# Cross-attention: split value products over row and column tiles, with a new head order from scores to output blocks

A Trainium2 kernel in raw Bass, reviewed for correctness before it was run.

## The reference

~~~python
import numpy as np
import jax
import jax.numpy as jnp
def _softmax(x, axis=-1):
    return jax.nn.softmax(x, axis=axis)
def _gelu(x):
    return jax.nn.gelu(x, approximate=True)
def _silu(x):
    return jax.nn.silu(x)
def _sigmoid(x):
    return jax.nn.sigmoid(x)
def _layernorm(x, axis=-1, eps=1e-05):
    m = jnp.mean(x, axis=axis, keepdims=True)
    v = jnp.var(x, axis=axis, keepdims=True)
    return (x - m) / jnp.sqrt(v + eps)
def _scatter_add(tgt, idx, src, axis=0):
    return tgt.at[idx].add(src)
def _segment_sum(src, seg, n):
    return jax.ops.segment_sum(src, seg, n)
kernel_name = 'mk_decoder_preln_d1_seqx_r8_3b52e6'
def setup_inputs(seed: int=0):
    np.random.seed(seed)
    _w = jnp.asarray
    def _rec_inputs():
        import jax
        import jax.numpy as jnp
        _rk = jax.random.key(seed)
        x = -0.0002928 + 1 * jax.random.normal(jax.random.fold_in(_rk, 1), (16, 64, 256), jnp.float32)
        _lenS = 64 - jax.random.randint(jax.random.fold_in(_rk, 7), (16,), 0, max(1, 64 // 4) + 1, jnp.int32)
        _lenS2 = 64 - jax.random.randint(jax.random.fold_in(_rk, 8), (16,), 0, max(1, 64 // 4) + 1, jnp.int32)
        _ctx_512P = jax.random.normal(jax.random.fold_in(_rk, 11), (16, 16, 64), jnp.float32)
        _ctx_512c = jax.random.dirichlet(jax.random.fold_in(_rk, 511), 0.3 * jnp.ones((16,), jnp.float32), (16, 64))
        _ctx_512t = jnp.einsum('bsk,bkd->bsd', _ctx_512c, _ctx_512P)
        _ctx_512t = _ctx_512t * jax.lax.rsqrt(jnp.mean(jnp.square(_ctx_512t)) + 1e-12) * 0.953939
        ctx_512 = 0.000227908 + 0.99994 * (_ctx_512t + 0.3 * jax.random.normal(jax.random.fold_in(_rk, 611), (16, 64, 64), jnp.float32))
        return (x, ctx_512)
    x, ctx_512 = _rec_inputs()
    def _L0_attn_setup():
        import jax, jax.numpy as jnp
        import numpy as np
        BLOCK = 32
        NUM_HEADS = 16
        HEAD_DIM = 128
        FP4_GRID = jnp.array([0.0, 0.5, 1.0, 1.5, 2.0, 3.0, 4.0, 6.0], dtype=jnp.float32)
        def quantize_to_mxfp4(w, block_size=BLOCK):
            D, F = w.shape
            blocks = w.reshape(D // block_size, block_size, F)
            amax = jnp.max(jnp.abs(blocks), axis=1)
            e = jnp.floor(jnp.log2(jnp.maximum(amax, 1e-12) / 6.0))
            scale = jnp.exp2(e)
            v = blocks / scale[:, None, :]
            idx = jnp.argmin(jnp.abs(jnp.abs(v)[..., None] - FP4_GRID), axis=-1)
            codes = jnp.sign(v) * FP4_GRID[idx]
            return (codes.reshape(D, F).astype(jnp.float32), scale.astype(jnp.float32))
        def _mxfp4_matmul(x, codes, scales, block_size=BLOCK):
            w = codes * jnp.repeat(scales, block_size, axis=0)
            return x @ w
        key = jax.random.key(seed)
        ks = jax.random.split(key, 9)
        B, S, D = (2, 256, 256)
        feat = NUM_HEADS * HEAD_DIM
        x = jax.random.normal(ks[0], (B, S, D), dtype=jnp.float32)
        def make_w(k, din, dout):
            w = jax.random.normal(k, (din, dout), dtype=jnp.float32) * (1.0 / np.sqrt(din))
            return quantize_to_mxfp4(w, BLOCK)
        wq_codes, wq_scales = make_w(ks[1], D, feat)
        wk_codes, wk_scales = make_w(ks[2], D, feat)
        wv_codes, wv_scales = make_w(ks[3], D, feat)
        wo_codes, wo_scales = make_w(ks[4], feat, D)
        bq = jnp.zeros((feat,), jnp.float32)
        bk = jnp.zeros((feat,), jnp.float32)
        bv = jnp.zeros((feat,), jnp.float32)
        bo = jnp.zeros((D,), jnp.float32)
        return {'x': x, 'wq_codes': wq_codes, 'wq_scales': wq_scales, 'bq': bq, 'wk_codes': wk_codes, 'wk_scales': wk_scales, 'bk': bk, 'wv_codes': wv_codes, 'wv_scales': wv_scales, 'bv': bv, 'wo_codes': wo_codes, 'wo_scales': wo_scales, 'bo': bo}
    _L0_attn_all = _L0_attn_setup()
    _L0_attn_in = {k: v for k, v in _L0_attn_all.items() if k in ('wq_codes', 'wq_scales', 'bq', 'wk_codes', 'wk_scales', 'bk', 'wv_codes', 'wv_scales', 'bv', 'wo_codes', 'wo_scales', 'bo')}
    del _L0_attn_all
    def _L0_xattn_setup():
        import jax, jax.numpy as jnp
        import numpy as np
        B, S, L = (2, 128, 128)
        DIM_Q, H, K, D_C, D_CQ, R = (256, 16, 128, 64, 192, 64)
        def _rope_tables(length, dim):
            inv = 1.0 / 10000.0 ** (jnp.arange(0, dim, 2, dtype=jnp.float32) / dim)
            f = jnp.arange(length, dtype=jnp.float32)[:, None] * inv[None, :]
            sin = jnp.repeat(jnp.sin(f), 2, axis=-1)
            cos = jnp.repeat(jnp.cos(f), 2, axis=-1)
            return (sin, cos)
        def _rotate_half(x):
            half = x.shape[-1] // 2
            return jnp.concatenate([-x[..., half:], x[..., :half]], axis=-1)
        def _apply_rope(x, sin, cos):
            return x * cos + _rotate_half(x) * sin
        key = jax.random.key(seed)
        ks = jax.random.split(key, 8)
        return {'hidden_q': jax.random.normal(ks[0], (B, S, DIM_Q), jnp.float32), 'kv_c': jax.random.normal(ks[1], (B, L, D_C), jnp.float32), 'Wq': jax.random.normal(ks[2], (H * K, DIM_Q), jnp.float32) / np.sqrt(DIM_Q).astype(np.float32), 'w_kc_q': jax.random.normal(ks[3], (H, K, D_CQ), jnp.float32) / np.sqrt(K).astype(np.float32), 'w_kc_kv': jax.random.normal(ks[4], (H, K, D_C), jnp.float32) / np.sqrt(K).astype(np.float32), 'W_qr': jax.random.normal(ks[5], (H, D_CQ, R), jnp.float32) / np.float32(np.sqrt(D_CQ) * np.sqrt(R)), 'W_kr': jax.random.normal(ks[6], (H, D_C, R), jnp.float32) / np.sqrt(D_C).astype(np.float32), 'Wo': jax.random.normal(ks[7], (DIM_Q, H * K), jnp.float32) / np.sqrt(H * K).astype(np.float32)}
    _L0_xattn_all = _L0_xattn_setup()
    _L0_xattn_in = {k: v for k, v in _L0_xattn_all.items() if k in ('Wq', 'w_kc_q', 'w_kc_kv', 'W_qr', 'W_kr', 'Wo')}
    del _L0_xattn_all
    def _L0_ffn_setup():
        import jax, jax.numpy as jnp
        import numpy as np
        DIM = 256
        INTER = 176
        E = 16
        TOPK = 4
        G = 4
        TOPK_G = 2
        N_SHARED = 2
        SHARED_INTER = N_SHARED * INTER
        ROUTE_SCALE = 1.0
        def _moe_forward(x, Wg, W1, W3, W2, Ws1, Ws3, Ws2):
            B, S, D = x.shape
            xt = x.reshape(-1, D)
            T = xt.shape[0]
            scores = jax.nn.softmax(xt @ Wg.T, axis=-1)
            sg = scores.reshape(T, G, E // G)
            group_scores = sg.max(axis=-1)
            gidx = jax.lax.top_k(group_scores, TOPK_G)[1]
            gmask = jax.nn.one_hot(gidx, G, dtype=jnp.float32).sum(axis=1) > 0
            masked = jnp.where(gmask[:, :, None], sg, -jnp.inf).reshape(T, E)
            topi = jax.lax.top_k(masked, TOPK)[1]
            weights = jnp.take_along_axis(scores, topi, axis=1) * ROUTE_SCALE
            combine = jnp.zeros((T, E), xt.dtype).at[jnp.arange(T)[:, None], topi].add(weights)
            h = jax.nn.silu(jnp.einsum('td,eid->eti', xt, W1)) * jnp.einsum('td,eid->eti', xt, W3)
            expert_out = jnp.einsum('eti,edi->etd', h, W2)
            y = jnp.einsum('etd,te->td', expert_out, combine)
            z = jax.nn.silu(xt @ Ws1.T) * (xt @ Ws3.T) @ Ws2.T
            return (y + z).reshape(B, S, D)
        key = jax.random.key(seed)
        ks = jax.random.split(key, 8)
        s = 0.02
        x = jax.random.normal(ks[0], (1, 256, DIM), dtype=jnp.float32)
        Wg = jax.random.normal(ks[1], (E, DIM), dtype=jnp.float32) * s
        W1 = jax.random.normal(ks[2], (E, INTER, DIM), dtype=jnp.float32) * s
        W3 = jax.random.normal(ks[3], (E, INTER, DIM), dtype=jnp.float32) * s
        W2 = jax.random.normal(ks[4], (E, DIM, INTER), dtype=jnp.float32) * s
        Ws1 = jax.random.normal(ks[5], (SHARED_INTER, DIM), dtype=jnp.float32) * s
        Ws3 = jax.random.normal(ks[6], (SHARED_INTER, DIM), dtype=jnp.float32) * s
        Ws2 = jax.random.normal(ks[7], (DIM, SHARED_INTER), dtype=jnp.float32) * s
        return {'x': x, 'Wg': Wg, 'W1': W1, 'W3': W3, 'W2': W2, 'Ws1': Ws1, 'Ws3': Ws3, 'Ws2': Ws2}
    _L0_ffn_all = _L0_ffn_setup()
    _L0_ffn_in = {k: v for k, v in _L0_ffn_all.items() if k in ('Wg', 'W1', 'W3', 'W2', 'Ws1', 'Ws3', 'Ws2')}
    del _L0_ffn_all
    return {'x': x, 'ctx_512': ctx_512, 'L0_attn_wq_codes': _L0_attn_in['wq_codes'], 'L0_attn_wq_scales': _L0_attn_in['wq_scales'], 'L0_attn_bq': _L0_attn_in['bq'], 'L0_attn_wk_codes': _L0_attn_in['wk_codes'], 'L0_attn_wk_scales': _L0_attn_in['wk_scales'], 'L0_attn_bk': _L0_attn_in['bk'], 'L0_attn_wv_codes': _L0_attn_in['wv_codes'], 'L0_attn_wv_scales': _L0_attn_in['wv_scales'], 'L0_attn_bv': _L0_attn_in['bv'], 'L0_attn_wo_codes': _L0_attn_in['wo_codes'], 'L0_attn_wo_scales': _L0_attn_in['wo_scales'], 'L0_attn_bo': _L0_attn_in['bo'], 'L0_xattn_Wq': _L0_xattn_in['Wq'], 'L0_xattn_w_kc_q': _L0_xattn_in['w_kc_q'], 'L0_xattn_w_kc_kv': _L0_xattn_in['w_kc_kv'], 'L0_xattn_W_qr': _L0_xattn_in['W_qr'], 'L0_xattn_W_kr': _L0_xattn_in['W_kr'], 'L0_xattn_Wo': _L0_xattn_in['Wo'], 'L0_ffn_Wg': _L0_ffn_in['Wg'], 'L0_ffn_W1': _L0_ffn_in['W1'], 'L0_ffn_W3': _L0_ffn_in['W3'], 'L0_ffn_W2': _L0_ffn_in['W2'], 'L0_ffn_Ws1': _L0_ffn_in['Ws1'], 'L0_ffn_Ws3': _L0_ffn_in['Ws3'], 'L0_ffn_Ws2': _L0_ffn_in['Ws2']}
def reference(x, ctx_512, L0_attn_wq_codes, L0_attn_wq_scales, L0_attn_bq, L0_attn_wk_codes, L0_attn_wk_scales, L0_attn_bk, L0_attn_wv_codes, L0_attn_wv_scales, L0_attn_bv, L0_attn_wo_codes, L0_attn_wo_scales, L0_attn_bo, L0_xattn_Wq, L0_xattn_w_kc_q, L0_xattn_w_kc_kv, L0_xattn_W_qr, L0_xattn_W_kr, L0_xattn_Wo, L0_ffn_Wg, L0_ffn_W1, L0_ffn_W3, L0_ffn_W2, L0_ffn_Ws1, L0_ffn_Ws3, L0_ffn_Ws2):
    import jax
    import jax.numpy as jnp
    def _L0_attn_ref(x, wq_codes, wq_scales, bq, wk_codes, wk_scales, bk, wv_codes, wv_scales, bv, wo_codes, wo_scales, bo):
        import jax, jax.numpy as jnp
        import numpy as np
        BLOCK = 32
        NUM_HEADS = 16
        HEAD_DIM = 128
        FP4_GRID = jnp.array([0.0, 0.5, 1.0, 1.5, 2.0, 3.0, 4.0, 6.0], dtype=jnp.float32)
        def quantize_to_mxfp4(w, block_size=BLOCK):
            D, F = w.shape
            blocks = w.reshape(D // block_size, block_size, F)
            amax = jnp.max(jnp.abs(blocks), axis=1)
            e = jnp.floor(jnp.log2(jnp.maximum(amax, 1e-12) / 6.0))
            scale = jnp.exp2(e)
            v = blocks / scale[:, None, :]
            idx = jnp.argmin(jnp.abs(jnp.abs(v)[..., None] - FP4_GRID), axis=-1)
            codes = jnp.sign(v) * FP4_GRID[idx]
            return (codes.reshape(D, F).astype(jnp.float32), scale.astype(jnp.float32))
        def _mxfp4_matmul(x, codes, scales, block_size=BLOCK):
            w = codes * jnp.repeat(scales, block_size, axis=0)
            return x @ w
        B, S, D = x.shape
        q = _mxfp4_matmul(x, wq_codes, wq_scales) + bq
        k = _mxfp4_matmul(x, wk_codes, wk_scales) + bk
        v = _mxfp4_matmul(x, wv_codes, wv_scales) + bv
        q = q.reshape(B, S, NUM_HEADS, HEAD_DIM)
        k = k.reshape(B, S, NUM_HEADS, HEAD_DIM)
        v = v.reshape(B, S, NUM_HEADS, HEAD_DIM)
        scores = jnp.einsum('bqhd,bkhd->bhqk', q, k) / jnp.sqrt(jnp.float32(HEAD_DIM))
        attn = jax.nn.softmax(scores, axis=-1)
        out = jnp.einsum('bhqk,bkhd->bqhd', attn, v).reshape(B, S, NUM_HEADS * HEAD_DIM)
        return _mxfp4_matmul(out, wo_codes, wo_scales) + bo
    def _L0_xattn_ref(hidden_q, kv_c, Wq, w_kc_q, w_kc_kv, W_qr, W_kr, Wo):
        import jax, jax.numpy as jnp
        import numpy as np
        B, S, L = (2, 128, 128)
        DIM_Q, H, K, D_C, D_CQ, R = (256, 16, 128, 64, 192, 64)
        def _rope_tables(length, dim):
            inv = 1.0 / 10000.0 ** (jnp.arange(0, dim, 2, dtype=jnp.float32) / dim)
            f = jnp.arange(length, dtype=jnp.float32)[:, None] * inv[None, :]
            sin = jnp.repeat(jnp.sin(f), 2, axis=-1)
            cos = jnp.repeat(jnp.cos(f), 2, axis=-1)
            return (sin, cos)
        def _rotate_half(x):
            half = x.shape[-1] // 2
            return jnp.concatenate([-x[..., half:], x[..., :half]], axis=-1)
        def _apply_rope(x, sin, cos):
            return x * cos + _rotate_half(x) * sin
        Bv, Sv, _ = hidden_q.shape
        _, Lv, _ = kv_c.shape
        q_hk = (hidden_q @ Wq.T).reshape(Bv, Sv, H, K)
        q_big = jnp.einsum('bshk,hkq->bshq', q_hk, w_kc_q)
        sin_q, cos_q = _rope_tables(Sv, D_CQ)
        q_big = _apply_rope(q_big, sin_q[None, :, None, :], cos_q[None, :, None, :])
        sin_k, cos_k = _rope_tables(Lv, D_C)
        kv_r = _apply_rope(kv_c, sin_k[None], cos_k[None])
        q_r = jnp.einsum('bshq,hqr->bhsr', q_big, W_qr)
        k_r = jnp.einsum('bld,hdr->bhlr', kv_r, W_kr)
        scores = jnp.einsum('bhsr,bhlr->bhsl', q_r, k_r)
        attn = jax.nn.softmax(scores, axis=-1)
        ctx_c = jnp.einsum('bhsl,bld->bhsd', attn, kv_r)
        ctx_lat = jnp.einsum('bhsd,hkd->bhsk', ctx_c, w_kc_kv)
        ctx = ctx_lat.transpose(0, 2, 1, 3).reshape(Bv, Sv, H * K)
        return ctx @ Wo.T
    def _L0_ffn_ref(x, Wg, W1, W3, W2, Ws1, Ws3, Ws2):
        import jax, jax.numpy as jnp
        import numpy as np
        DIM = 256
        INTER = 176
        E = 16
        TOPK = 4
        G = 4
        TOPK_G = 2
        N_SHARED = 2
        SHARED_INTER = N_SHARED * INTER
        ROUTE_SCALE = 1.0
        def _moe_forward(x, Wg, W1, W3, W2, Ws1, Ws3, Ws2):
            B, S, D = x.shape
            xt = x.reshape(-1, D)
            T = xt.shape[0]
            scores = jax.nn.softmax(xt @ Wg.T, axis=-1)
            sg = scores.reshape(T, G, E // G)
            group_scores = sg.max(axis=-1)
            gidx = jax.lax.top_k(group_scores, TOPK_G)[1]
            gmask = jax.nn.one_hot(gidx, G, dtype=jnp.float32).sum(axis=1) > 0
            masked = jnp.where(gmask[:, :, None], sg, -jnp.inf).reshape(T, E)
            topi = jax.lax.top_k(masked, TOPK)[1]
            weights = jnp.take_along_axis(scores, topi, axis=1) * ROUTE_SCALE
            combine = jnp.zeros((T, E), xt.dtype).at[jnp.arange(T)[:, None], topi].add(weights)
            h = jax.nn.silu(jnp.einsum('td,eid->eti', xt, W1)) * jnp.einsum('td,eid->eti', xt, W3)
            expert_out = jnp.einsum('eti,edi->etd', h, W2)
            y = jnp.einsum('etd,te->td', expert_out, combine)
            z = jax.nn.silu(xt @ Ws1.T) * (xt @ Ws3.T) @ Ws2.T
            return (y + z).reshape(B, S, D)
        return _moe_forward(x, Wg, W1, W3, W2, Ws1, Ws3, Ws2)
    x = x + _L0_attn_ref(_layernorm(x, axis=-1), L0_attn_wq_codes, L0_attn_wq_scales, L0_attn_bq, L0_attn_wk_codes, L0_attn_wk_scales, L0_attn_bk, L0_attn_wv_codes, L0_attn_wv_scales, L0_attn_bv, L0_attn_wo_codes, L0_attn_wo_scales, L0_attn_bo)
    x = x + _L0_xattn_ref(_layernorm(x, axis=-1), ctx_512, L0_xattn_Wq, L0_xattn_w_kc_q, L0_xattn_w_kc_kv, L0_xattn_W_qr, L0_xattn_W_kr, L0_xattn_Wo)
    x = x + _L0_ffn_ref(_layernorm(x, axis=-1), L0_ffn_Wg, L0_ffn_W1, L0_ffn_W3, L0_ffn_W2, L0_ffn_Ws1, L0_ffn_Ws3, L0_ffn_Ws2)
    return x
_drawn_inputs = setup_inputs
def setup_inputs(seed=0):
    import zlib
    import numpy as np
    out = dict(_drawn_inputs(seed))
    spreads = {'L0_attn_bq': (0.0, 0.659),
     'L0_attn_bk': (0.0, 0.8),
     'L0_attn_bv': (0.0, 0.1),
     'L0_attn_bo': (0.0, 0.1)}
    factors = {'L0_ffn_Wg': 8.0,
     'L0_ffn_W1': 8.0,
     'L0_ffn_W3': 8.0,
     'L0_ffn_W2': 8.0,
     'L0_ffn_Ws1': 3.087,
     'L0_ffn_Ws3': 3.028,
     'L0_ffn_Ws2': 3.03}
    for name, (base, spread) in spreads.items():
        noise = np.random.default_rng([zlib.crc32(name.encode()), seed]).standard_normal(out[name].shape)
        drawn = base * np.exp(spread * noise) if base else spread * noise
        out[name] = jnp.asarray(drawn.astype(out[name].dtype))
    for name, factor in factors.items():
        out[name] = (out[name] * factor).astype(out[name].dtype)
    return out
~~~

## The kernel before

This version passed the check below.

Parts that the change does not touch are left out, as marked.

~~~python
from contextlib import ExitStack
import concourse.bass as bass
from concourse import mybir
F = mybir.dt.float32
R = mybir.dt.float32r
ALU = mybir.AluOpType
ACT = mybir.ActivationFunctionType
AX = mybir.AxisListType.X
NT = 8
NH = 16
NU = 18
INV_SQRT_D = 128.0 ** -0.5
NE = 16
NB = 47
NF = NE
NL = NB - NF
NX = 10
AHEAD = 6
CAP = 1024
SPARE = NE * CAP
ROW = 258
EW_E = 2432
EXPERT_AT = (0, 4, 5, 12, 13, 1, 15, 9, 10, 3, 2, 14, 11, 8, 6, 7)
EARLY = 5
BEFORE = 9
BY_POOL = (2, 3)
GROUPS = ((0, 3), (3, 3), (6, 2))
BY_TANH = 8
DIRECT = 4
RINGED = (6, 2)
BLOCKS_OF = [min(NF + 4 * t + 3, NB - DIRECT) for t in range(NT)]
STORES = 5
MIDDLE_TO = 16
# ... lines 34 to 207 left out
ORDER = list(stage_order())
# ... lines 209 to 264 left out
def program(nc, x, codes, scl, woc, wos, bq, bk, bv, bo, tabs, cks, plan, empty, kvc, wqr, wkr, kckv, wot,
            wqx, kcq, wg, w13, w2, ex, out):
    with ExitStack() as ctx:
        def sem(name):
            return ctx.enter_context(nc.semaphore(name))
# ... lines 270 to 314 left out
        MF = ofs[0]
# ... lines 316 to 319 left out
        W = at("W", R1, [128, 2, 3, 2048], R)
# ... lines 321 to 328 left out
        places = [R1]
        def beside(name, shape, dt=F):
            size = 4
            for d in shape[1:]:
# ... lines 333 to 342 left out
        def corner(k):
            def take(name, shape, dt=F):
                size = 4
                for d in shape[1:]:
# ... lines 347 to 361 left out
        EW = at("EW", E0, [128, NE * EW_E], R)
# ... lines 363 to 389 left out
        V = at("V", R3 + 16384, [128, 4, 512])
        Pb = at("Pb", R3 + 24576, [128, 16, 64])
        PT = [at(f"PT{i}", R3 + 32768 + 2048 * i, [128, 512]) for i in range(2)]
# ... lines 393 to 397 left out
        PX = at("PX", R3 + 36864, [128, 2, 8, 64])
        CT = at("CT", R3 + 40960, [128, 8, 128])
# ... lines 400 to 403 left out
        ring = [kv_at]
        def turn_by_turn(name, n, shape, dt=F):
            size = 4 * shape[1]
            ring[0] += n * size
# ... lines 408 to 422 left out
        rows_of = nc.dram_tensor("rows_of_experts", (SPARE + 128, ROW), F).ap()
        parts_of = nc.dram_tensor("parts_of_tokens", (4 * 1024, 256), F).ap()
# ... lines 425 to 428 left out
        psum = nc.alloc_psum_tensor("psum", [128, 4096], F)
# ... lines 430 to 459 left out
        s_gate, s_route, s_rexp, s_pad = sem("gate"), sem("route"), sem("route_exp"), sem("pad")
        s_less, s_top, s_cum = sem("route_less"), sem("route_top"), sem("choices_before")
        s_copies, s_disp, s_meta, s_pos, s_table = (sem(n) for n in ("copies", "dispatch", "meta", "positions",
                                                                     "table"))
        s_rows, s_ex_hi, s_ex_pool, s_ex_dve = sem("row_numbers"), sem("ex_hi"), sem("ex_by_pool"), sem("ex_by_dve")
        s_bsl, s_bx_hi, s_bt_hi, s_one = (sem(n) for n in ("bsilu", "bx_hi", "bt_hi", "one"))
        s_sum4 = sem("sum4")
        s_sl, s_sl2, s_gt_hi, s_y = sem("silu"), sem("silu2"), sem("gt_hi"), sem("y")
        def wqk(hq, h):
            return (s_wqk_pool, 1 + h) if hq == 0 else (s_wqk_dve, 1) if hq == 1 else (s_wqk_pool, hq + 3)
        def wv(hq):
            return (s_wv_dve, 1) if hq == 0 else (s_wv_pool, hq)
        def wo_(hq):
            return s_wo_pool, hq + 1
        def wide(hq, k):
            return 3 * hq + k + 2
        def sm_of(t):
            return sm2 if t in (4, 6) else sm
        def by_bank(t):
            return [b3(t[:, 512 * n:512 * n + 512], 64) for n in range(2)]
        def by_side(t):
            sides = t[:, :].rearrange("p (h a k) -> p a h k", a=2, h=8)
            return [sides[:, n] for n in range(2)]
        def by_batch(ap):
            return ap.rearrange("p (h b s) -> p b h s", b=2, s=64)
        def values_of(c, i):
            banks = ps.two("pv", c, i)
            if banks == (2, 3):
                both = psum[:, 1024:2048].rearrange("p (b c) -> p b c", c=512)[:, :, 0:256]
                return [((slice(None), slice(0, 2)), both.rearrange("p b (h s) -> p b h s", s=64))]
            return [((slice(None), n), b3(ps.ap[b][:, 0:256], 64)) for n, b in enumerate(banks)]
        def tensor_program():
            te = Engine(nc.tensor)
            pe = nc.tensor
            ring = [0, 1, 4, 5]
            def free(b):
                if b >= 6:
                    te.wait_ge(s_x2, 8)
                te.wait_ge(ps.drained[b], ps.turn[b])
                if b in ps.lent:
                    te.wait_ge(*ps.lent.pop(b))
            def take(*name, steps=1):
                b = ring.pop(0)
                ring.append(b)
# ... lines 504 to 541 left out
            def scores(c):
# ... lines 543 to 546 left out
                for n in range(2):
                    te.wait_ge(ps.drained[2 + n], sides[n][1])
                for i in range(4):
                    n = i // 2
# ... lines 551 to 702 left out
            def cross_scores(t):
                g, i = divmod(t, 4)
                te.wait_ge(*ps.emptied("lat", g, 7))
                te.wait_ge(*ps.emptied("kv", 3))
                sides = [ps.place(2 + n, "cs", t, n) for n in range(2)]
                for n in range(2):
                    te.wait_ge(ps.drained[2 + n], sides[n][1])
                for hp in range(8):
                    for q in range(2):
                        for odd in range(2):
                            r, o = slice(64 * odd, 64 * odd + 64), 128 * i + 64 * q
                            mm = pe.matmul(sides[odd][0][64 * q:64 * q + 64, 64 * hp:64 * hp + 64],
                                           qP[g][r, hp, o:o + 64], kv1[r, 2 * t + q, r], start=True, stop=True)
                            if hp == 7 and q == 1:
                                mm.then_inc(ps.full[2 + odd], 1)
            def cross_turn(t):
                for n in range(2):
                    b, ap = take("ct", t, n)
                    te.wait_ge(s_cp, 2 * t + 2)
                    for k in range(4):
                        mm = pe.transpose(ap[:, 128 * k:128 * k + 128],
                                          sm_of(t)[:, 512 * n + 128 * k:512 * n + 128 * k + 128], ident[:, :])
                    mm.then_inc(ps.full[b], 1)
            def cross_values(t):
                for q in range(2):
                    b, ap = take("cv", t, q)
                    te.wait_ge(*ps.emptied("ct", t, 0))
                    te.wait_ge(*ps.emptied("ct", t, 1))
                    pe.matmul(ap, kv2[:, 2 * t + q, :], PX[:, q, :, :].rearrange("p h s -> p (h s)"),
                              start=True, stop=True).then_inc(ps.full[b], 1)
            def cross_out(t):
                b, ap = take("co", t)
                te.wait_ge(*ps.emptied("cv", t, 0))
                te.wait_ge(*ps.emptied("cv", t, 1))
                te.wait_ge(*ps.emptied("fb", 3))
                for hp in range(8):
                    mm = pe.matmul(ap[:, 0:256], CT[:, hp, :], Fb[:, hp, :], start=(hp == 0), stop=(hp == 7))
                mm.then_inc(ps.full[b], 1)
            def logits(n):
                t0, some = GROUPS[n]
                b, ap = take("lg", n)
                te.wait_ge(s_gate, 2)
                for t in range(t0, t0 + some):
                    te.wait_ge(*ps.emptied("xT", 2, t))
                    k = 0
                    for kt in range(2):
                        for w, xp in ((wgh, xTh), (wgh, xTl), (wgl, xTh)):
                            mm = pe.matmul(ap[:, 16 * (t - t0):16 * (t - t0) + 16], xp[:, kt, 128 * t:128 * t + 128],
                                           w[:, kt, 0:16], start=(k == 0), stop=(k == 5))
                            k += 1
                mm.then_inc(ps.full[b], 1)
# ... lines 754 to 785 left out
            def rank(n):
# ... lines 787 to 793 left out
                pe.matmul(dst, one[:, :].to_broadcast([128, 128]),
                          cum[:, t0:t0 + some, :].rearrange("p t e -> p (t e)"), start=False,
                          stop=True).then_inc(ps.full[b], 1)
            def table(part):
                if part == 0:
# ... lines 799 to 857 left out
            def block_down(b):
# ... lines 859 to 866 left out
                pe.matmul(ap[:, 0:256], hi[:, 128:256], piece(b, 2176, 256), start=False,
                          stop=True).then_inc(ps.full[6 + b % 2], 1)
            def direct(k):
                b = NB - DIRECT + k
# ... lines 871 to 898 left out
        def scalar_program():
# ... lines 900 to 905 left out
            def norm_turn(s, t):
# ... lines 907 to 911 left out
                act(xTh[:, :, 128 * t:128 * t + 128], b3(ps.of("xT", s, t)[:, 0:256], 128),
                    ACT.Copy).then_inc(s_xT_hi, 1)
            def qk(c, h):
                i = 4 * (c % 4) + h
# ... lines 916 to 925 left out
            def v_out(c, i):
                if i % 2 == 0:
                    sc_.wait_ge(*ps.filled("v", c, i))
                    if c > 0:
                        sc_.wait_ge(*ps.filled("pv", c - 1, i))
                    act(V[:, i, :], ps.of("v", c, i), ACT.Copy).then_inc(ps.drain("v", c, i), 1)
            def exp(c):
                for n in range(2):
                    sc_.wait_ge(*ps.emptied("s", c, n))
                    part_ = by_bank(sm)[n]
                    act(part_, part_, ACT.Exp, scale=INV_SQRT_D).then_inc(s_exp, 1)
            def turn(c, i):
                sc_.wait_ge(*ps.filled("turn", c, i))
# ... lines 939 to 945 left out
                act(dst[0:64, :, 0:4:2, :], src[0:64], ACT.Copy)
                act(dst[64:128, :, 1:4:2, :], src[64:128], ACT.Copy).then_inc(ps.drain("turn", c, i), 1)
            def parts(c, i):
                sc_.wait_ge(*ps.filled("pv", c, i))
# ... lines 950 to 953 left out
            def context_turn():
                for q in range(4):
                    sc_.wait_ge(*ps.filled("kv", q))
                    act(kv1[:, 4 * q:4 * q + 4, :], b3(ps.of("kv", q), 128),
                        ACT.Copy).then_inc(ps.drain("kv", q), 1)
            def query_key_blocks():
                sc_.wait_ge(s_wv_pool, 3)
                for pair in range(2):
                    for odd in range(2):
                        sc_.wait_ge(*ps.filled("mb", 2 * pair + odd))
                        act(Mb[:, 2 * pair:2 * pair + 2, odd, :, :].rearrange("p q k c -> p q (k c)"),
                            b3(ps.of("mb", 2 * pair + odd), 256), ACT.Copy).then_inc(ps.drain("mb", 2 * pair + odd), 1)
            def out_blocks():
                for q in range(4):
                    sc_.wait_ge(*ps.filled("fb", q))
                    act(Fb[:, 2 * q:2 * q + 2, :], b3(ps.of("fb", q), 256), ACT.Copy).then_inc(ps.drain("fb", q), 1)
            def query_weights(m):
                for h in (2 * m, 2 * m + 1):
                    sc_.wait_ge(*ps.filled("aw", h))
                    sc_.wait_ge(*ps.filled("v", 7, 3))
                    act(Ah[:, :, :, 96 * h:96 * h + 96],
                        ps.of("aw", h)[:, 0:384].rearrange("p (k a d) -> p k a d", k=2, a=2),
                        ACT.Copy).then_inc(s_aw_hi, 1)
            def latents_end(g, q):
                for hp in (2 * q, 2 * q + 1):
                    sc_.wait_ge(*ps.filled("lat", g, hp))
                    if g == 0:
                        sc_.wait_ge(*ps.filled("s", 7, 1))
                    else:
                        sc_.wait_ge(*ps.filled("aw", 15))
                    act(qP[g][:, hp, :], ps.of("lat", g, hp), ACT.Copy).then_inc(ps.drain("lat", g, hp), 1)
            def cross_exp(t):
                for n in range(2):
                    sc_.wait_ge(*ps.emptied("cs", t, n))
                    part_ = by_side(sm_of(t))[n]
                    act(part_, part_, ACT.Exp, scale=1.0).then_inc(s_exp, 1)
            def cross_turn(t):
                for n in range(2):
                    sc_.wait_ge(*ps.filled("ct", t, n))
                    if t == 0:
                        sc_.wait_ge(s_outs, 32)
                    else:
                        sc_.wait_ge(*ps.filled("cv", t - 1, 1))
                    act(PX[:, :, 4 * n:4 * n + 4, :], ps.of("ct", t, n).rearrange("p (h b s) -> p b h s", b=2, s=64),
                        ACT.Copy).then_inc(ps.drain("ct", t, n), 1)
            def cross_values(t):
                for q in range(2):
                    sc_.wait_ge(*ps.filled("cv", t, q))
                    if t > 0:
                        sc_.wait_ge(*ps.filled("co", t - 1))
                    act(CT[:, :, 64 * q:64 * q + 64], b3(ps.of("cv", t, q), 64),
                        ACT.Copy).then_inc(ps.drain("cv", t, q), 1)
            def route(n, part):
                if part == 0:
                    some = GROUPS[n][1]
                    sc_.wait_ge(*ps.emptied("lg", n))
                    part_ = work[n > 0].ex_l[:, 0:some, :]
                    act(part_, part_, ACT.Exp).then_inc(s_rexp, 1)
            def split13():
                sc_.wait_ge(d_shared, 16)
                sc_.wait_ge(s_outs, 32)
                act(w13h[:, :, :], w13r[:, :, :], ACT.Copy).then_inc(s_w13_hi, 1)
            def split2():
                sc_.wait_ge(d_shared, 32)
                act(w2h[:, :, :], w2r[:, :, :], ACT.Copy).then_inc(s_w2_hi, 1)
            def copies(t):
                sc_.wait_ge(*ps.emptied("lat", 1, 7))
                sc_.wait_ge(s_xh, 17 + t)
                if t >= 4:
                    sc_.wait_ge(d_scat[t - 4], 64)
                act(xe[:, t % 4, :, 0:256], xh[:, t % 4, :].unsqueeze(1).to_broadcast([128, 4, 256]),
                    ACT.Copy).then_inc(s_copies, 1)
            def expert_in(i):
                if i >= BEFORE:
# ... lines 1028 to 1033 left out
            def expert(i):
                o = EW_E * EXPERT_AT[i]
                sc_.wait_ge(d_ex[i], 16)
                act(EW[:, o:o + 1216], exr[i][:, :], ACT.Copy).then_inc(s_ex_hi, 1)
            def hidden(t):
                for u in range(2):
# ... lines 1040 to 1042 left out
                    act(sl[t % 2][:, u, :], ps.of("h", t, u)[:, 0:176], ACT.Tanh if t < BY_TANH else ACT.Silu,
                        scale=0.5 if t < BY_TANH else 1.0).then_inc(s_sl, 1)
            def turn_hidden(t):
                sc_.wait_ge(*ps.filled("gt", t))
                if t >= 2:
                    sc_.wait_ge(*ps.filled("y", t - 2))
                act(gTh[t % 2][:, :], ps.of("gt", t)[:, 0:384], ACT.Copy).then_inc(s_gt_hi, 1)
            def block_turn(b):
                sc_.wait_ge(*ps.filled("bx", b))
                if b >= 2:
                    sc_.wait_ge(*ps.filled("bh", b - 2))
                act(xgh[b % 2][:, :], ps.of("bx", b)[:, 0:256], ACT.Copy).then_inc(s_bx_hi, 1)
            def block_hidden(b):
                sc_.wait_ge(*ps.filled("bh", b))
                if b >= 2:
                    sc_.wait_ge(*ps.emptied("bh", b - 2))
                act(bsl[b % 2][:, :], ps.of("bh", b)[:, 0:176], ACT.Silu).then_inc(s_bsl, 1)
            def block_back(b):
                sc_.wait_ge(*ps.filled("bt", b))
                if b >= 2:
                    sc_.wait_ge(*ps.filled("by", b - 2))
                act(bth[b % 2][:, :], ps.of("bt", b)[:, 0:256], ACT.Copy).then_inc(s_bt_hi, 1)
            def block_down(b):
                sc_.wait_ge(*ps.filled("by", b))
# ... lines 1067 to 1080 left out
        def vector_program():
# ... lines 1082 to 1084 left out
            def norm(s, tiles):
# ... lines 1086 to 1097 left out
                for t in tiles:
                    ve.wait_ge(s_mv, k + t)
                    ve.wait_ge(s_half, 2)
                    tt_(bst[:, t % 4, 7:8], bst[:, t % 4, 7:8], eps[:, :], ALU.add).then_inc(s_var, 1)
            def center(s, tiles):
                k = 8 * s + 1
# ... lines 1104 to 1115 left out
            def norm_turn(s, t):
                ve.wait_ge(s_xT_hi, 8 * s + t + 1)
                tt_(xTl[:, :, 128 * t:128 * t + 128], b3(ps.of("xT", s, t)[:, 0:256], 128),
                    f32(xTh[:, :, 128 * t:128 * t + 128]), ALU.subtract).then_inc(ps.drain("xT", s, t), 1)
            nc.vector.memset(sclB[:, 0:2, :, 0:256], 0.0).then_inc(s_clean, 1)
            def scales(hq, k, piece=None):
# ... lines 1122 to 1141 left out
                ve.wait_ge(d_raw[0][1], 16)
                ve.wait_ge(s_scl, wide(0, 1))
                tt_(W[:, :, 2:3, 0:512], raw[0][:, 2:3, :, :].rearrange("p m k c -> p k m c"),
                    sclB[:, 2:3, :, :].rearrange("p m k c -> p k m c"), ALU.mult).then_inc(s_wv_dve, 1)
            def qk(c, h):
                if h == 3:
                    i = 4 * (c % 4) + h
                    ve.wait_ge(d_cst, 48)
                    if c > 0:
                        ve.wait_ge(*ps.filled("s", c - 1, 1))
                    ve.wait_ge(*ps.filled("qk", c, h, 1))
                    ts_(kT[:, h, :], ps.of("qk", c, h, 1), bks[:, i:i + 1], None,
                        ALU.add).then_inc(ps.drain("qk", c, h, 1), 1)
            def v_out(c, i):
                if i % 2 == 1:
                    ve.wait_ge(*ps.filled("v", c, i))
                    if c > 0:
                        ve.wait_ge(*ps.filled("pv", c - 1, i))
                    copy(V[:, i, :], ps.of("v", c, i)).then_inc(ps.drain("v", c, i), 1)
            def less_max(k, to, *name):
                for n in range(2):
                    s3, m3 = b3(ps.of(*name, n), 64), to[n]
                    m = mx[:, 8 * n:8 * n + 8]
                    ve.wait_ge(*ps.filled(*name, n))
                    red(m, s3, AX, ALU.max).then_inc(s_mx, 1)
                    ve.wait_ge(s_mx, k + n + 1)
                    tt_(m3, s3, m.unsqueeze(2).to_broadcast([128, 8, 64]),
                        ALU.subtract).then_inc(ps.drain(*name, n), 1)
            def scores(c):
                if c > 0:
                    ve.wait_ge(s_pb, 2 * c)
                less_max(2 * c, by_bank(sm), "s", c)
            def inverse_sums(k, n, of):
                g = slice(8 * n, 8 * n + 8)
                ve.wait_ge(s_exp, k + n + 1)
                red(sums[:, g], of[n], AX, ALU.add).then_inc(s_sum, 1)
                ve.wait_ge(s_sum, k + n + 1)
                nc.vector.reciprocal(rs[:, g], sums[:, g]).then_inc(s_rs, 1)
                ve.wait_ge(s_rs, k + n + 1)
            def probs(c):
                m3 = b3(sm[:, :], 64)
                for n in range(2):
                    inverse_sums(2 * c, n, by_bank(sm))
                    g = slice(8 * n, 8 * n + 8)
                    if c > 0:
                        ve.wait_ge(*ps.filled("turn", c - 1, 3))
                    tt_(Pb[:, g, :], m3[:, g, :], rs[:, g].unsqueeze(2).to_broadcast([128, 8, 64]),
                        ALU.mult).then_inc(s_pb, 1)
            def parts(c, i):
                ve.wait_ge(s_ot_hi, 4 * c + i + 1)
                for of, src in values_of(c, i):
                    op = tt_(by_batch(OTl[i % 2][:, :])[of], src, by_batch(f32(OTh[i % 2][:, :]))[of], ALU.subtract)
                op.then_inc(ps.drain("pv", c, i), 1)
            def bias():
                ve.wait_ge(d_cst, 48)
                ve.wait_ge(d_tab, 32)
                copy(bv2[:, :, 0], bvs[:, :]).then_inc(s_bv, 1)
                ve.wait_ge(s_bv, 1)
                tt_(bv2[:, :, 1], bvs[:, :], f32(bv2[:, :, 0]), ALU.subtract).then_inc(s_bv, 1)
                ve.wait_ge(*ps.filled("bias"))
                ve.wait_ge(s_kv2, 2)
                copy(bias_rows[0], ps.of("bias")[0:2, 0:128])
                copy(bias_rows[1], ps.of("bias")[0:2, 128:256]).then_inc(ps.drain("bias"), 1)
            def bias_row():
                ve.wait_ge(*ps.filled("bias_row"))
                stt(out=rowb[:, :], in0=ps.of("bias_row")[:, 0:256], scalar=-2.0, in1=rowb[:, :], op0=ALU.mult,
                    op1=ALU.add).then_inc(ps.drain("bias_row"), 1)
            def rows(g):
                ve.wait_ge(s_outs, 16 * g + 16)
                ve.wait_ge(s_xb, 1)
                for i in range(4):
                    tt_(xs[:, 4 * g + i, :], ps.ap[6 + i // 2][:, 256 * (i % 2):256 * (i % 2) + 256],
                        xs[:, 4 * g + i, :], ALU.add).then_inc(s_x2, 1)
            def query_weights(m):
                for h in (2 * m, 2 * m + 1):
                    ve.wait_ge(s_aw_hi, h + 1)
                    tt_(Al[:, :, :, 96 * h:96 * h + 96],
                        ps.of("aw", h)[:, 0:384].rearrange("p (k a d) -> p k a d", k=2, a=2),
                        f32(Ah[:, :, :, 96 * h:96 * h + 96]), ALU.subtract).then_inc(ps.drain("aw", h), 1)
            def rotate(g, j):
                k = 12 * g + j
# ... lines 1223 to 1242 left out
                if g == 0:
# ... lines 1244 to 1246 left out
                    else:
                        ve.wait_ge(*ps.filled(*quad_before(k)))
                    tt_(rp[k % 6][:, 1, :], tt[2][:, :], tt[3][:, :], ALU.add).then_inc(s_rp_hi, 1)
            def gate():
                ve.wait_ge(d_fw, 48)
                copy(wgh[:, :, :], wgr[:, :, :]).then_inc(s_gate, 1)
                ve.wait_ge(s_gate, 1)
                tt_(wgl[:, :, :], wgr[:, :, :], f32(wgh[:, :, :]), ALU.subtract).then_inc(s_gate, 1)
            def cross_scores(t):
                if t == 0:
                    ve.wait_ge(s_pb, 16)
                elif t <= 3:
                    ve.wait_ge(*ps.filled("ct", t - 1, 1))
                elif t == 4:
                    ve.wait_ge(*ps.emptied("lat", 1, 7))
                else:
                    ve.wait_ge(*ps.filled("ct", t - 2, 1))
                less_max(16 + 2 * t, by_side(sm_of(t)), "cs", t)
            def cross_norm(t, n):
                inverse_sums(16 + 2 * t, n, by_side(sm_of(t)))
                m3 = by_side(sm_of(t))[n]
                tt_(m3, m3, rs[:, 8 * n:8 * n + 8].unsqueeze(2).to_broadcast([128, 8, 64]),
                    ALU.mult).then_inc(s_cp, 1)
            def cross_out(t):
                ve.wait_ge(*ps.filled("co", t))
                tt_(xs[:, t, :], ps.of("co", t)[:, 0:256], xs[:, t, :], ALU.add).then_inc(ps.drain("co", t), 1)
            def pad():
                ve.wait_ge(*ps.emptied("lat", 1, 7))
                for i in range(2):
                    nc.vector.memset(gg[i][:, 352:384], 0.0).then_inc(s_pad, 1)
                nc.vector.memset(work[1].gm[:, :, 4:8], -1.0)
            def ready():
                nc.vector.memset(work[0].gm[:, :, 4:8], -1.0)
                nc.vector.memset(one[:, :], 1.0).then_inc(s_one, 1)
                nc.vector.memset(cum[:, 0, :], 0.0).then_inc(s_cum, 1)
                ve.wait_ge(d_plan, 16)
            def route(n, part):
                t0, some = GROUPS[n]
                r, a, k, w = 11 * n, slice(0, some), t0, work[n > 0]
                def wide(ap, size):
                    return ap.unsqueeze(2).to_broadcast([128, some, size])
                if part == 0:
                    src = b3(ps.of("lg", n)[:, 0:16 * some], 16)
                    ve.wait_ge(*ps.filled("lg", n))
                    red(w.g4[:, a], src, AX, ALU.max).then_inc(s_less, 1)
                    ve.wait_ge(s_less, n + 1)
                    tt_(w.ex_l[:, a, :], src, wide(w.g4[:, a], 16), ALU.subtract).then_inc(ps.drain("lg", n), 1)
                if part == 1:
                    ve.wait_ge(s_rexp, n + 1)
                    red(w.g4[:, a], w.ex_l[:, a, :], AX, ALU.add).then_inc(s_route, 1)
                    ve.wait_ge(s_route, r + 1)
                    nc.vector.reciprocal(w.g4[:, a], w.g4[:, a]).then_inc(s_route, 1)
# ... lines 1299 to 1301 left out
                    red(w.gm[:, a, 0:4], w.sc[:, a, :].rearrange("p t (g e) -> p t g e", e=4), AX,
                        ALU.max).then_inc(s_route, 1)
                    ve.wait_ge(s_route, r + 4)
                    for i in range(some):
                        nc.vector.max(w.gv[:, i, :], w.gm[:, i, :]).then_inc(s_top, 1)
                    for i in range(some):
                        ve.wait_ge(s_top, 4 * k + i + 1)
# ... lines 1309 to 1312 left out
                    tt_(w.gsel[:, a, :, :], count16[:, 0:4].unsqueeze(1).unsqueeze(1).to_broadcast([128, some, 2, 4]),
                        w.gif[:, a, :].unsqueeze(3).to_broadcast([128, some, 2, 4]), ALU.is_equal).then_inc(s_route, 1)
                    ve.wait_ge(s_route, r + 6)
                    stt(out=w.gneg[:, a, :], in0=w.gsel[:, a, 0, :], scalar=-1.0, in1=w.gsel[:, a, 1, :], op0=ALU.add,
                        op1=ALU.add).then_inc(s_route, 1)
                    ve.wait_ge(s_route, r + 7)
                    tt_(w.mk2[:, a, :].rearrange("p t (g e) -> p t g e", e=4),
                        w.sc[:, a, :].rearrange("p t (g e) -> p t g e", e=4),
                        w.gneg[:, a, :].unsqueeze(3).to_broadcast([128, some, 4, 4]), ALU.add).then_inc(s_route, 1)
                if part == 2:
                    ve.wait_ge(s_route, r + 8)
                    for i in range(some):
                        nc.vector.max(w.tv[:, i, :], w.mk2[:, i, :]).then_inc(s_top, 1)
                    for i in range(some):
                        ve.wait_ge(s_top, 4 * k + 2 * some + i + 1)
# ... lines 1328 to 1332 left out
                    tt_(w.oh[:, a, :, :], count16.unsqueeze(1).unsqueeze(1).to_broadcast(four),
                        w.tif[:, a, :].unsqueeze(3).to_broadcast(four), ALU.is_equal).then_inc(s_route, 1)
                    ve.wait_ge(s_route, r + 10)
                    red(mask[:, t0:t0 + some, :], w.oh[:, a, :, :].rearrange("p t k e -> p t e k"), AX,
                        ALU.add).then_inc(s_route, 1)
                    ve.wait_ge(s_route, r + 11)
                    for t in range(t0, t0 + some):
                        ve.wait_ge(s_cum, t + 1)
                        tt_(cum[:, t + 1, :], cum[:, t, :], mask[:, t, :], ALU.add).then_inc(s_cum, 1)
            def dispatch(n):
                t0, some = GROUPS[n]
# ... lines 1344 to 1350 left out
                for t in range(t0, t0 + some):
                    copy(xe[:, t % 4, :, 256:257].bitcast(i32),
                         dst_id[:, 4 * t:4 * t + 4].unsqueeze(2)).then_inc(s_meta, 1)
                    copy(xe[:, t % 4, :, 257:258], w.tv[:, t - t0, 0:4].unsqueeze(2)).then_inc(s_meta, 1)
                ve.wait_ge(*ps.filled("rank", n))
                tt_(w.prod[:, a, :, :], w.oh[:, a, :, :],
# ... lines 1357 to 1362 left out
                stt(out=posi[:, t0:t0 + some, :], in0=w.tif[:, a, :], scalar=float(CAP), in1=w.rsel[:, a, :], op0=ALU.mult,
                    op1=ALU.add).then_inc(s_pos, 1)
                copy(spent[:, n:n + 1], ps.of("rank", n)[:, 0:1]).then_inc(ps.drain("rank", n), 1)
            def table(part):
                if part == 0:
                    ve.wait_ge(d_plan, 16)
                    ve.wait_ge(*ps.filled("count"))
                    tt_(more[:, :, :], ps.of("count")[:, 0:2].unsqueeze(2).to_broadcast([128, 2, 8]),
                        thr.unsqueeze(1).to_broadcast([128, 2, 8]), ALU.is_gt).then_inc(ps.drain("count"), 1)
                    ve.wait_ge(*ps.emptied("count"))
                    red(begun[:, :], more[:, :, :], AX, ALU.add).then_inc(s_table, 1)
                    ve.wait_ge(s_table, 1)
                    stt(out=begins, in0=begun[:, 0:1], scalar=1.0, in1=begun[:, 1:2], op0=ALU.max,
                        op1=ALU.is_lt).then_inc(s_table, 1)
                    stt(out=rowf[:, 0:1], in0=begun[:, 0:1], scalar=128.0, in1=list_at, op0=ALU.mult,
                        op1=ALU.add).then_inc(s_table, 1)
                    ve.wait_ge(s_table, 3)
                    tt_(rowf[:, 0:1], rowf[:, 0:1], begins, ALU.mult).then_inc(s_rows, 1)
# ... lines 1381 to 1414 left out
            def turn_low(t):
                ve.wait_ge(s_gt_hi, t + 1)
                tt_(gTl[t % 2][:, :], ps.of("gt", t)[:, 0:384], f32(gTh[t % 2][:, :]),
                    ALU.subtract).then_inc(ps.drain("gt", t), 1)
            def add_shared(t):
                ve.wait_ge(*ps.filled("y", t))
                tt_(xs[:, t, :], ps.of("y", t)[:, 0:256], xs[:, t, :], ALU.add).then_inc(ps.drain("y", t), 1)
            def block_turn(b):
                ve.wait_ge(s_bx_hi, b + 1)
# ... lines 1424 to 1586 left out
        def sync_program():
# ... lines 1588 to 1631 left out
            def out_blocks():
                sp.wait_ge(*ps.filled("mb", 3))
                dma(Fk[:, :, :], kckv).then_inc(d_fw, 16)
                dma(Fo[:, :, :], wot).then_inc(d_fw, 16)
                sp.wait_ge(*ps.filled("fb", 3))
                dma(wgr[:, :, :], wg).then_inc(d_fw, 16)
# ... lines 1638 to 1671 left out
            def fetch(b):
# ... lines 1673 to 1680 left out
                if b < NF:
                    row = CAP * b
                    dma(xg[b % NX][:, :], rows_of[row:row + 128, :]).then_inc(d_xg[b % NX], 16)
                    return
                sp.wait_ge(*ps.emptied("table"))
                row = nc.s_assert_within(nc.sync.value_load(rowi[0:1, 0, b - NF:b - NF + 1]), 0, SPARE,
                                         skip_runtime_bounds_check_because=(
                                             "the table gives 128 times a block of an expert's list, or the spare"))
                dma(xg[b % NX][:, :], rows_of[bass.ds(row, 128), :]).then_inc(d_xg[b % NX], 16)
            def results(t):
                last = BLOCKS_OF[t] - 1
# ... lines 1692 to 1756 left out
def layout(i):
# ... lines 1758 to 1767 left out
    r["wos"] = c(i["L0_attn_wo_scales"].reshape(4, 4, 4, 256).transpose(0, 2, 1, 3))
    for n in ("bq", "bk", "bv"):
        r[n] = c(i["L0_attn_" + n].reshape(16, 128).T)
    r["bo"] = c(i["L0_attn_bo"])
    kv = i["ctx_512"].transpose(1, 0, 2)
    r["kvc"] = c(np.concatenate([kv, kv], axis=0))
    qr, kr = i["L0_xattn_W_qr"], i["L0_xattn_W_kr"]
    wqr = np.zeros((128, 16, 128), f)
    wkr = np.zeros((128, 8, 64), f)
    for h in range(NH):
        q, n = divmod(h, 4)
        a, unit = n % 2, n // 2
        wkr[64 * a:64 * a + 64, 2 * q + unit] = kr[h].T
        for rows, tile in enumerate(((0, 1, 2, 2)[n], (0, 0, 1, 2)[n])):
            begin = 128 * (3 * q + tile) + 64 * rows
            lo, hi = max(96 * h, begin), min(96 * h + 96, begin + 64)
            for half in range(2):
                d = slice(lo - 96 * h + 96 * half, hi - 96 * h + 96 * half)
                at = slice(lo - begin + 64 * rows, hi - begin + 64 * rows)
                wqr[64 * a:64 * a + 64, 4 * q + 2 * half + unit, at] = qr[h, d].T
    r["wqr"], r["wkr"] = wqr, wkr
    r["kckv"] = c(i["L0_xattn_w_kc_kv"].transpose(1, 0, 2))
    r["wot"] = c(i["L0_xattn_Wo"].T.reshape(16, 128, 256).transpose(1, 0, 2))
    r["wqx"] = c(i["L0_xattn_Wq"].reshape(4, 4, 128, 256).transpose(0, 2, 1, 3))
    r["kcq"] = c(i["L0_xattn_w_kc_q"].reshape(4, 4, 128, 192).transpose(0, 2, 1, 3))
    wg = np.zeros((128, 2, 128), f)
    wg[:, :, 0:16] = i["L0_ffn_Wg"].T.reshape(2, 128, 16).transpose(1, 0, 2)
    r["wg"] = wg
    u = np.stack([i["L0_ffn_Ws1"].reshape(2, 176, 256), i["L0_ffn_Ws3"].reshape(2, 176, 256)], axis=1)
    r["w13"] = c(u.reshape(1, 704, 2, 128).transpose(0, 3, 2, 1))
    w2 = np.zeros((1, 384, 256), f)
    w2[0, 0:352] = i["L0_ffn_Ws2"].T
    r["w2"] = c(w2.reshape(1, 3, 128, 256).transpose(0, 2, 1, 3))
    ex = np.zeros((NE, 128, 1216), f)
    u = np.concatenate([i["L0_ffn_W1"], i["L0_ffn_W3"]], axis=1)
    ex[:, :, 0:704] = u.reshape(NE, 352, 2, 128).transpose(0, 3, 2, 1).reshape(NE, 128, 704)
    v = i["L0_ffn_W2"].transpose(0, 2, 1)
    ex[:, :, 704:960] = v[:, 0:128]
    ex[:, 0:48, 960:1216] = v[:, 128:176]
    ex[:, 64:112, 960:1216] = v[:, 128:176]
    r["ex"] = ex
    r.update(constants())
    return r
def kernel(**inputs):
# ... lines 1812 to 1818 left out
    for name, a in arrays.items():
        ins[f"in_{name}"] = a
        aps[name] = nc.dram_tensor(f"in_{name}", a.shape, _mybir.dt.from_np(a.dtype), kind="ExternalInput").ap()
    out = nc.dram_tensor("out_0", (128, 8, 256), _mybir.dt.float32, kind="ExternalOutput").ap()
# ... lines 1823 to 1827 left out
~~~

## The change

The value product of cross-attention used a 128-row block-diagonal `kv2`, so half of its multiplications were by zero. The change issues 64x64 tiles instead: each half of the rows multiplies only its own diagonal block and writes its own PSUM bank, so tiles in different row groups can overlap. To put both column halves into each bank, `by_side` stores every second head pair in swapped order. The host reorders the heads of `kckv` and `wot` to match the new order of `CT`.

~~~diff
--- before.py
+++ after.py
@@ -477,10 +477,12 @@
             return sm2 if t in (4, 6) else sm
         def by_bank(t):
             return [b3(t[:, 512 * n:512 * n + 512], 64) for n in range(2)]
         def by_side(t):
-            sides = t[:, :].rearrange("p (h a k) -> p a h k", a=2, h=8)
-            return [sides[:, n] for n in range(2)]
+            four = t[:, :].rearrange("p (h f k) -> p h f k", f=4, k=64)
+            return [four[:, :, 0:4:3, :], four[:, :, 1:3, :]]
+        def b4(t2, c):
+            return t2.rearrange("p (h f c) -> p h f c", f=2, c=c)
         def by_batch(ap):
             return ap.rearrange("p (h b s) -> p b h s", b=2, s=64)
         def values_of(c, i):
             banks = ps.two("pv", c, i)
@@ -723,14 +725,20 @@
                         mm = pe.transpose(ap[:, 128 * k:128 * k + 128],
                                           sm_of(t)[:, 512 * n + 128 * k:512 * n + 128 * k + 128], ident[:, :])
                     mm.then_inc(ps.full[b], 1)
             def cross_values(t):
+                both = [take("cv", t, row)[1] for row in range(2)]
+                te.wait_ge(*ps.emptied("ct", t, 0))
+                te.wait_ge(*ps.emptied("ct", t, 1))
                 for q in range(2):
-                    b, ap = take("cv", t, q)
-                    te.wait_ge(*ps.emptied("ct", t, 0))
-                    te.wait_ge(*ps.emptied("ct", t, 1))
-                    pe.matmul(ap, kv2[:, 2 * t + q, :], PX[:, q, :, :].rearrange("p h s -> p (h s)"),
-                              start=True, stop=True).then_inc(ps.full[b], 1)
+                    for side in range(2):
+                        for row in range(2):
+                            r = slice(64 * row, 64 * row + 64)
+                            mm = pe.matmul(both[row][64 * side:64 * side + 64, 256 * q:256 * q + 256],
+                                           kv2[r, 2 * t + q, r], PX[r, q, row ^ side:8:2, :],
+                                           start=True, stop=True)
+                            if q == 1 and side == 1:
+                                mm.then_inc(ps.filled("cv", t, row)[0], 1)
             def cross_out(t):
                 b, ap = take("co", t)
                 te.wait_ge(*ps.emptied("cv", t, 0))
                 te.wait_ge(*ps.emptied("cv", t, 1))
@@ -996,14 +1004,15 @@
                         sc_.wait_ge(*ps.filled("cv", t - 1, 1))
                     act(PX[:, :, 4 * n:4 * n + 4, :], ps.of("ct", t, n).rearrange("p (h b s) -> p b h s", b=2, s=64),
                         ACT.Copy).then_inc(ps.drain("ct", t, n), 1)
             def cross_values(t):
-                for q in range(2):
-                    sc_.wait_ge(*ps.filled("cv", t, q))
+                for row in range(2):
+                    sc_.wait_ge(*ps.filled("cv", t, row))
                     if t > 0:
                         sc_.wait_ge(*ps.filled("co", t - 1))
-                    act(CT[:, :, 64 * q:64 * q + 64], b3(ps.of("cv", t, q), 64),
-                        ACT.Copy).then_inc(ps.drain("cv", t, q), 1)
+                    act(CT[:, 4 * row:4 * row + 4, :].rearrange("p j (q s) -> p j q s", q=2),
+                        ps.of("cv", t, row).rearrange("p (q j s) -> p j q s", q=2, j=4),
+                        ACT.Copy).then_inc(ps.drain("cv", t, row), 1)
             def route(n, part):
                 if part == 0:
                     some = GROUPS[n][1]
                     sc_.wait_ge(*ps.emptied("lg", n))
@@ -1159,23 +1168,27 @@
                         ve.wait_ge(*ps.filled("pv", c - 1, i))
                     copy(V[:, i, :], ps.of("v", c, i)).then_inc(ps.drain("v", c, i), 1)
             def less_max(k, to, *name):
                 for n in range(2):
-                    s3, m3 = b3(ps.of(*name, n), 64), to[n]
                     m = mx[:, 8 * n:8 * n + 8]
                     ve.wait_ge(*ps.filled(*name, n))
-                    red(m, s3, AX, ALU.max).then_inc(s_mx, 1)
+                    red(m, b3(ps.of(*name, n), 64), AX, ALU.max).then_inc(s_mx, 1)
                     ve.wait_ge(s_mx, k + n + 1)
-                    tt_(m3, s3, m.unsqueeze(2).to_broadcast([128, 8, 64]),
-                        ALU.subtract).then_inc(ps.drain(*name, n), 1)
+                    if name[0] == "s":
+                        tt_(to[n], b3(ps.of(*name, n), 64), m.unsqueeze(2).to_broadcast([128, 8, 64]),
+                            ALU.subtract).then_inc(ps.drain(*name, n), 1)
+                    else:
+                        tt_(to[n], b4(ps.of(*name, n), 64), b4(m, 1).to_broadcast([128, 4, 2, 64]),
+                            ALU.subtract).then_inc(ps.drain(*name, n), 1)
             def scores(c):
                 if c > 0:
                     ve.wait_ge(s_pb, 2 * c)
                 less_max(2 * c, by_bank(sm), "s", c)
             def inverse_sums(k, n, of):
                 g = slice(8 * n, 8 * n + 8)
                 ve.wait_ge(s_exp, k + n + 1)
-                red(sums[:, g], of[n], AX, ALU.add).then_inc(s_sum, 1)
+                s = sums[:, g]
+                red(s if len(of[n].shape) == 3 else s.rearrange("p (h f) -> p h f", f=2), of[n], AX, ALU.add).then_inc(s_sum, 1)
                 ve.wait_ge(s_sum, k + n + 1)
                 nc.vector.reciprocal(rs[:, g], sums[:, g]).then_inc(s_rs, 1)
                 ve.wait_ge(s_rs, k + n + 1)
             def probs(c):
@@ -1264,9 +1277,9 @@
                 less_max(16 + 2 * t, by_side(sm_of(t)), "cs", t)
             def cross_norm(t, n):
                 inverse_sums(16 + 2 * t, n, by_side(sm_of(t)))
                 m3 = by_side(sm_of(t))[n]
-                tt_(m3, m3, rs[:, 8 * n:8 * n + 8].unsqueeze(2).to_broadcast([128, 8, 64]),
+                tt_(m3, m3, b4(rs[:, 8 * n:8 * n + 8], 1).to_broadcast([128, 4, 2, 64]),
                     ALU.mult).then_inc(s_cp, 1)
             def cross_out(t):
                 ve.wait_ge(*ps.filled("co", t))
                 tt_(xs[:, t, :], ps.of("co", t)[:, 0:256], xs[:, t, :], ALU.add).then_inc(ps.drain("co", t), 1)
@@ -1785,10 +1798,11 @@
                 d = slice(lo - 96 * h + 96 * half, hi - 96 * h + 96 * half)
                 at = slice(lo - begin + 64 * rows, hi - begin + 64 * rows)
                 wqr[64 * a:64 * a + 64, 4 * q + 2 * half + unit, at] = qr[h, d].T
     r["wqr"], r["wkr"] = wqr, wkr
-    r["kckv"] = c(i["L0_xattn_w_kc_kv"].transpose(1, 0, 2))
-    r["wot"] = c(i["L0_xattn_Wo"].T.reshape(16, 128, 256).transpose(1, 0, 2))
+    joined = [4 * j + (2 * row if side == 0 else 3 - 2 * row) for row in range(2) for j in range(4) for side in range(2)]
+    r["kckv"] = c(i["L0_xattn_w_kc_kv"].transpose(1, 0, 2)[:, joined])
+    r["wot"] = c(i["L0_xattn_Wo"].T.reshape(16, 128, 256).transpose(1, 0, 2)[:, joined])
     r["wqx"] = c(i["L0_xattn_Wq"].reshape(4, 4, 128, 256).transpose(0, 2, 1, 3))
     r["kcq"] = c(i["L0_xattn_w_kc_q"].reshape(4, 4, 128, 192).transpose(0, 2, 1, 3))
     wg = np.zeros((128, 2, 128), f)
     wg[:, :, 0:16] = i["L0_ffn_Wg"].T.reshape(2, 128, 16).transpose(1, 0, 2)
~~~

## The check

The check is the build for the chip, then a run in the instruction-level simulator with its race detector on. The run must end, and the outputs must be finite and agree with the reference within bounds. The ways it can end:

A. it passes
B. a data race: two accesses to the same memory (SBUF, PSUM or DRAM) that nothing orders, a PSUM bank conflict among them
C. a semaphore race: a wait that different increments can meet, or an increment or clear that is not ordered with a wait and can change what the wait sees
D. deadlock or hang: instructions wait on each other for ever, whether the build finds the cycle, the simulator stops, or the run times out
E. NaN or inf turns up in an output or on the way
F. wrong values: finite, but they differ from the reference by more than the check allows
G. a read of memory that was never written or still holds another tile's data, or an access out of bounds
H. the build refuses the kernel: no space, an operand or instruction that the hardware rules do not allow, or a check of the builder such as low-precision accumulation
I. the chip stops the program with an error

## The review, before the run

**Head order.** `cross_scores` puts head 2·hp+odd in bank `odd` at column 64·hp. The new `by_side` sends side 0 to f = 0, 3 and side 1 to f = 1, 2 of each 256-column group. Chunk 2j therefore holds (odd 0, odd 1) and chunk 2j+1 holds (odd 1, odd 0).

After the transposes, half `row` of a chunk with parity `row ^ side` belongs to odd = `side`. The head is 4j + 2·(row^side) + side. `joined` gives 4j+2·row for side 0 and 4j+3−2·row for side 1, in order (row, j, side). These agree, so `Fb` slot 4·row+j wants the heads that bank `row` holds at position j. The same permutation is applied to `kckv` and `wot`.

**Softmax.** `b4(ps.of(*name, n), 64)`, `b4(m, 1)` and `b4(rs..., 1)` all run as (j, f) with hp = 2j+f, matching `to[n]`. The sum is written through `"p (h f) -> p h f"` in the same order. The self-attention path keeps its three-dimensional form. Three free dimensions are already used by `route`. Safe.

**PSUM and the array.** Bank `both[row]` is written only from row group 64·row, so different row tiles never share a bank, as in `cross_scores`. The q=0 and q=1 products use disjoint columns and each is a complete `start=True, stop=True` product. A later start clears bits, not data (the Trainium skill's "PSUM — Partial Sum Buffer"). Safe.

**Semaphores.** Each bank gets one increment, at q=1 and side=1, on its last matmul. Row 1's increment sits on the last matmul of the stage. Hence `sc_.wait_ge(*ps.filled("cv", t - 1, 1))` still protects `PX`. `CT` is protected by `filled("co", t - 1)`, and `cross_out` waits for both drains.

Taking both banks before the first matmul moves one wait earlier. In the code shown only scalar's `cross_values` waits on the first bank alone, and it next waits on the second. A cycle would already have existed before the change. No new deadlock or race is visible.

**The copy into `CT`: least trust.** The matmuls write bank `row` as 256·q + 64·j + s, that is (q, j, s). `cross_out` reads `CT[:, hp, :]` as 128 tokens, so `CT` must be (j, q, s).

The destination view is `"p j (q s) -> p j q s"`, shape [128,4,2,64]. The source view is `"p (q j s) -> p q j s"`, shape [128,2,4,64]. The source was split but its dimensions were never exchanged; it needed `-> p j q s`. The `PX` copy nearby does exchange them: `"p (h b s) -> p b h s"`.

Both views walk 512 contiguous columns, so an elementwise stream is a plain flat copy. Destination column 64 (j=0, q=1) receives source column 64 (q=0, j=1). Column 128 (j=1, q=0) receives (q=0, j=2). Column 256 (j=2, q=0) receives (q=1, j=0).

Of the eight 64-column blocks in each row bank, only the first (j=0, q=0) and last (j=3, q=1) land correctly. The other six carry another head's context, several of them from the other batch element. `cross_out` then multiplies them by the wrong `Fb` blocks and adds the result to `xs` in every tile, and the routing inherits it. All values stay finite, and the error is the size of the cross-attention term itself.

**Refusal by the builder.** The copy's two views have equal element counts but different shapes. The value matmul pairs a [64,256] output with a [64,4,64] moving operand. A strict shape check on either would stop the build first. The care taken to match shapes in `less_max` and in the reduction makes such a check plausible. Nothing shown proves one for activation, and the hardware needs only equal counts.

**Uninitialised reads.** All of `PX` and both diagonal blocks of `kv2` were already read by the old product. The eight products fill both banks and the two copies fill `CT`. Safe.

Chances: A 3%, B 3%, C 1%, D 2%, E 1%, F 57%, G 1%, H 31%, I 1%.

Forecast: F

## The result

The version passed the check. It also gave the right result on a Trainium2 chip.

## Which parts matter

Each of these was run through the same check:

- the change without its part at lines 727 to 732 (from `for q in range(2):`) of the kernel before: gave wrong values ("output 0 (16, 64, 256): relative error 6.620e-01 (under 2e-2 is asked for); farthest at (1, 0, 236): -22.827531814575195 for 9.575042724609375")
- the change without its part at lines 1000 to 1005 (from `for q in range(2):`) of the kernel before: gave wrong values ("output 0 (16, 64, 256): relative error 6.100e-01 (under 2e-2 is asked for); farthest at (1, 0, 236): -19.944751739501953 for 9.575042724609375")
- the change without its part at lines 1163 to 1169 (from `s3, m3 = b3(ps.of(*name, n), 64), to[n]`) of the kernel before: passed the check

## Why

**Least certain: the copy from the value banks to `CT`.** The products write a bank as (q, j, s): `both[row][64 * side:64 * side + 64, 256 * q:256 * q + 256]` receives `PX[r, q, row ^ side:8:2, :]`. `cross_out` reads `CT[:, hp, :]` as 128 tokens, so slot `4 * row + j` must hold (q, s).

The scalar copy must therefore pair element (j, q, s) of `CT[:, 4 * row:4 * row + 4, :]` with bank column 256·q + 64·j + s. If it streamed both sides as 512 plain columns, six of eight blocks would be misplaced, as the review computes. That slip itself was not run.

The pass, in the simulator and on the chip, shows that the blocks arrive where `cross_out` wants them. The change prints that order: `"p j (q s) -> p j q s"` for `CT` and `"p (q j s) -> p j q s"` for the bank, so both views are [128, 4, 2, 64] and walk as (j, q, s).

Two runs show how tightly the copy and the products depend on each other. With the old copy beside the new products the error was "6.100e-01". With the old products beside the new copy it was "6.620e-01".

**Head order.** `by_side` puts side 0 at f = 0 and 3, and side 1 at f = 1 and 2. Chunk 2j holds heads 4j and 4j+1 in its lower and upper half; chunk 2j+1 holds 4j+3 and 4j+2.

The product for `row` and `side` reads half `row` of the chunk with parity `row ^ side`:
- row 0 gives head 4j on side 0 and 4j+3 on side 1;
- row 1 gives 4j+2 on side 0 and 4j+1 on side 1.

That is what `joined` lists. It is applied to both `kckv` and `wot`; permuting only one would pair a head's value block with another head's output block. That slip was not run.

**Softmax.** Maxima and sums stay per head, with hp = 2j + f. The change without its `less_max` part passed. The old [128, 8, 64] operands therefore work against the new [128, 4, 2, 64] destination. The four-dimensional form there is not needed for the result, and the builder does not refuse that difference of shape.

**PSUM banks.** The Trainium skill's "PSUM — Partial Sum Buffer" says that writes from different row tiles of the array into one bank and quadrant collide when they run together. Here the bank is chosen by `row`, so each bank takes writes from one row group only. Choosing it by `q`, as before, would put both row groups into one bank. That was not run.

The q = 0 and q = 1 results use separate columns of a bank. Each is complete with `start=True, stop=True`, so a later start loses no partial sum.

**Semaphores.** Of its four products, each bank increments once, at `if q == 1 and side == 1`. Row is the innermost loop, so row 1's increment is on the last of the eight products. Hence `sc_.wait_ge(*ps.filled("cv", t - 1, 1))` still covers every read of `PX` before it is rewritten. Incrementing at q = 0 could have released the copy with half a bank missing (not run).

Before the products, TensorE waits for `emptied("ct", t, 0)` and `emptied("ct", t, 1)`. On the `CT` side, the copy waits for `filled("co", t - 1)`, and `cross_out` waits for both drains. The race detector found nothing.

**Not settled.** The lines that define `act`, `b3` and part of `take` are left out, so how `act` lowers the copy's operands is inferred from the pass; the order of their dimensions is printed in the change. No run isolates `by_side`, `joined` or the reduction, and no run shows whether the tiles save time.

## On a chip

The Trainium skill's PSUM page says that the chip reports a collision of two row groups in one bank and quadrant rather than arbitrating. The code gives each row group its own bank, and the reported chip run gave the right result. Speed is not shown.

## The review in hindsight

The forecast F was wrong. The step that decided it was "The source was split but its dimensions were never exchanged; it needed `-> p j q s`." From there the arithmetic is sound, but its premise is false: the change prints the source view as `"p (q j s) -> p j q s"`, and the `"p (q j s) -> p q j s"` that the review quotes does not stand in it. By the review's own count, two views walking in different orders would misplace six of eight blocks in each row bank, and the check passed.

What was taken without checking is the review's own quotation of the source view; the dimensions it calls never exchanged are exchanged in the printed line. The right-hand sides of the two `rearrange` strings in the change had to be compared with the quotations letter by letter. Only then could an argument rest on the position of one letter. The operands in `less_max`, `cross_norm` and the reduction were all given matching shapes, which the review itself noticed. That was a reason to re-read this one line rather than to raise the chance of a refusal.

The 31% for H rested on a strict shape check. The run without the `less_max` part weakens that: it passed with [128, 8, 64] against [128, 4, 2, 64] on VectorE.

The rest held up: the derivation of `joined`, one bank per row group, the single increment per bank, and the protection of `PX` and `CT`.

## What to carry to other kernels

When a change reorders heads or blocks, write the index order at each hand-over: producer's bank, copy, consumer, and host-side weights. A producer and the copy that unpacks it must agree on that order; here changing either without the other gave an error above 0.6. Before forecasting a fault from one rearrange string, compare the string with the source and check both operands' walking order. Different shapes with the same element order need not be a fault, as the run with the old `less_max` shows.
